# A change to a kernel

A Trainium2 kernel in raw Bass. Each change is traced through the code before it is run; then its result is given, and at the end why.

## The inputs

The reference program's inputs, by name, type and shape:

~~~text
L0_attn_hidden_states: float32 [8, 512, 256]
L0_attn_Wq: float32 [256, 384]
L0_attn_Wk: float32 [256, 384]
L0_attn_Wv: float32 [256, 384]
L0_attn_Wa: float32 [256, 6]
L0_attn_Wb: float32 [256, 6]
L0_attn_Wg: float32 [256, 384]
L0_attn_Wo: float32 [384, 256]
L0_attn_conv_q: float32 [384, 4]
L0_attn_conv_k: float32 [384, 4]
L0_attn_conv_v: float32 [384, 4]
L0_attn_rms_w: float32 [64]
L0_ffn_centroids: float32 [16, 256]
L0_ffn_gate_bias: float32 [16]
L0_ffn_wg_s: float32 [256, 256]
L0_ffn_wu_s: float32 [256, 256]
L0_ffn_wd_s: float32 [256, 256]
L0_ffn_wg: float32 [16, 256, 128]
L0_ffn_wu: float32 [16, 256, 128]
L0_ffn_wd: float32 [16, 128, 256]
L1_attn_W_K: float32 [16, 128, 256]
L1_attn_W_Q: float32 [16, 128, 256]
L1_attn_W_V: float32 [16, 128, 256]
L1_attn_W_O: float32 [256, 2048]
L1_ffn_lut: float32 [16]
L1_ffn_gate_idx: int32 [688, 256]
L1_ffn_up_idx: int32 [688, 256]
L1_ffn_down_idx: int32 [256, 688]
~~~

## The kernel

This version passes the check below. Parts that the changes do not touch are left out, as marked.

~~~python
from contextlib import ExitStack
import math
import numpy as np
import concourse.bass as bass
from concourse import mybir
ALU = mybir.AluOpType
ACT = mybir.ActivationFunctionType
F32 = mybir.dt.float32
F32R = mybir.dt.float32r
BF16 = mybir.dt.bfloat16
I32 = mybir.dt.int32
AX_X = mybir.AxisListType.X
P = 128
NB, T, D = 8, 512, 256
NT = T // P
# ... lines 16 to 23 left out
NH, DH = 16, 128
# ... lines 25 to 58 left out
NG = NB * NH
# ... lines 60 to 67 left out
LN_PARTS = (1, 4, 8, 11, 14)
def two_layer_program(nc, x_in, w0, wab, cw, invf, rmsw, wo0, cent, gbias, wexp, iota16, tri, tileno, wpair, fidx, lut, out):
    ctx = ExitStack()
    with ctx:
# ... lines 72 to 77 left out
        x1 = nc.dram_tensor("x1_between_stages", [NB, T, D], F32, kind="Internal").ap()
        bank = [ctx.enter_context(nc.psum_tensor(f"bank{i}", [P, 512], F32)) for i in range(8)]
# ... lines 80 to 93 left out
        with ExitStack() as first_layer:
# ... lines 95 to 98 left out
            ge_even, go_even = (sa(name, [P, RT, T]) for name in ("ge0", "go0"))
            w8 = [sa(f"w8_{part}", [P, KD, 8, ROW], F32R) for part in ("high", "low")]
            ge_odd, go_odd = (sa(name, [P, RT, T]) for name in ("ge1", "go1"))
            ge, go = [ge_even, ge_odd], [go_even, go_odd]
            ve, vo, sn, cs, al, be = (sa(name, [P, RT, T]) for name in ("ve", "vo", "sn", "cs", "al", "be"))
            sq = [sa(f"sq{i}", [P, 2, T]) for i in range(2)]
            oe, oo = (sa(name, [P, 2, T]) for name in ("oe", "oo"))
            tt = sa("tt", [P, 4, T])
            ang = [sa(f"ang{i}", [P, T]) for i in range(2)]
            turns = [sa(f"turns{i}", [P, T]) for i in range(2)]
            hT2 = [sa(f"hT2_{part}", [P, 2, KD, T], F32R) for part in ("high", "low")]
# ... lines 110 to 113 left out
            hm = sa("hm", [P, 2, KD, T])
# ... lines 115 to 151 left out
        fa2 = [sb(f"fa2_{part}", [P, NM, T], F32R) for part in ("high", "low")]
        with ExitStack() as experts_pass:
# ... lines 154 to 163 left out
            sx("over_scratch", [P, 10 * T])
# ... lines 165 to 170 left out
        h2 = [split(f"h2{i}", [P, KD, T]) for i in range(2)]
        f2 = split("f2", [P, KD, T])
        yg = sb("yg", [P, NT, 2, D])
        q2 = split("q2", [P, T])
        k2 = split("k2", [P, T])
        v2 = [split(f"v2{i}", [P, NT, 2, DH]) for i in range(2)]
        pr = sb("pr", [P, NT, T])
        p2 = split("p2", [P, 3, T])
        q_first, k_first, p_last = (sb(name, [P, P]) for name in ("q_first", "k_first", "p_last"))
        v_last = [sb(f"v_last{i}", [P, 2, DH]) for i in range(2)]
        z2 = split("z2", [P, T])
# ... lines 182 to 184 left out
        fsg = [sb(f"fsg{i}", [P, T]) for i in range(2)]
        ft = [sb(f"ft{i}", [P, T]) for i in range(2)]
# ... lines 187 to 293 left out
        s_ql = sem("q_split")
        s_kh = sem("k_high")
        s_kl = sem("k_split")
        s_vh = sem("v_high")
        s_vl = sem("v_split")
        s_s = sem("scores_bank")
        s_msk = sem("score_masked_bank")
        s_mx = sem("score_max_bank")
        s_e = sem("exps")
        s_t = sem("probs_transposed_bank")
        s_ph = sem("probs_high_bank")
        s_pl = sem("probs_split_bank")
        s_z = sem("z_product")
        s_zh = sem("z_high")
        s_zl = sem("z_split")
        s_o = sem("out_product_bank")
        s_ob = sem("out_product_added")
        s_ri = sem("row_sum_inverted")
        s_fwh = sem("ffn_weights_high")
        s_fw = sem("ffn_weights_split")
        s_fg = sem("ffn_gate_product")
        s_fu = sem("ffn_up_product")
        s_fs = sem("ffn_silu")
        s_fm = sem("ffn_activation")
        s_fh = sem("ffn_activation_high")
        s_fa = sem("ffn_activation_split")
        s_fd = sem("ffn_down_bank")
        s_fadd = sem("ffn_down_added")
        CONST_DMAS, CONST2_DMAS = 4, 11
        block = ctx.enter_context(nc.Block())
        def stored(engine):
            for i in range(4):
                engine.wait_ge(s_yst[i], 16 * NTILE // 8)
        def first_layer_over(engine):
            engine.wait_ge(s_acc, 2 * NU)
            for i in range(2):
                engine.wait_ge(s_sc[i], 16 * 2 * UT * NU // 2)
        def rows(ap):
            return ap.rearrange("(n p) d -> p n d", p=P)
        def row_parts(r):
            if r == SPLIT_ROW:
                return ((slice(0, P), 1, slice(P // 2, ROW)), (slice(0, P // 2), 0, slice(P, ROW)))
# ... lines 336 to 342 stand in the diff
            if i == 0:
                return bank[2][:, 3 * P:4 * P]
# ... lines 345 to 351 stand in the diff
                if u >= 3:
                    sp.wait_ge(s_x1s[u % 3], 32 * (u // 3))
                for ab in range(2):
                    sp.dma_start(xu[u % 3][ab][:], rows(x_in[2 * u + ab, :, :])).then_inc(s_x[u % 3], 16)
            load_unit(0)
            for dst, src in ((w8raw[:, :, 0:6, :], w0), (wabs[:], wab), (cws[:], cw), (invfs[:], invf)):
                sp.dma_start(dst, src).then_inc(s_const, 16)
            for dst, src in ((rmsws[:], rmsw), (wo_all[:], wo0[0:P]), (wo_rest[0:P // 2], wo0[P:ROW]),
                             (wo_rest[P // 2:P], wo0[P:ROW]), (cents[:], cent), (gbiass[:], gbias), (iotas[:], iota16),
                             (before32, tri), (tilenos[:], tileno), (luts[:], lut),
                             (wsh[:], wexp[NEXP:NE].rearrange("e p n -> p e n"))):
                sp.dma_start(dst, src).then_inc(s_const2, 16)
            for u in range(1, 3):
                load_unit(u)
            sp.wait_ge(s_setup, 1)
            sp.wait_ge(s_hl, 4)
            for n in range(NTILE // 8):
                sp.dma_start(xsort[n * 8 * P:(n + 1) * 8 * P, :].rearrange("(t p) d -> p t d", p=P),
                             zero[:].unsqueeze(1).to_broadcast([P, 8, D])).then_inc(s_zero, 16)
            def load_indices(c):
                if c >= 2:
                    sp.wait_ge(s_lidx, c - 1)
                sp.dma_start(fidxs[:, c, :], fidx[c, :, :]).then_inc(s_fidx[c % 2], 16)
            for u in range(NU):
                for ab in range(2):
                    sp.wait_ge(s_acc, 2 * u + ab + 1)
                    sp.dma_start(x1[2 * u + ab, :, :].rearrange("(n p) d -> p n d", p=P), xu[u % 3][ab][:]
                                 ).then_inc(s_x1s[u % 3], 16)
                if u + 3 < NU:
                    load_unit(u + 3)
                if u == NU - 2:
                    sp.wait_ge(s_pv, 12 * NU)
                    sp.wait_ge(s_pg, 12 * NU)
                    for c in range(EARLY_CHUNKS):
                        load_indices(c)
                    sp.wait_ge(s_gm, RT * NU)
                    sp.wait_ge(s_ms, RT * NU)
                    sp.dma_start(wres[:], wexp[0:NEXP].rearrange("e p n -> p e n")).then_inc(s_wres, 16)
            def pair_weights(p, w):
                return ((s_wr[p], wraw[p][:, 0:4 * D], w[:, 0:4 * D]),
                        (s_wrv[p], wraw[p][:, 4 * D:6 * D], w[:, 4 * D:6 * D]),
# ... lines 393 to 428 left out
        def _(pool):
# ... lines 430 to 512 left out
            for g in range(NG):
                if g + 1 < NG:
                    low_out_weights(g + 1, (g + 1) % 2, (g + 1) // 2 % 2)
                if g + 2 < NG:
                    low_qk_weights(g + 2, g % 2, (g + 2) // 2 % 2)
                n = g // 2 + 2
                if g % 2 and n < NG // 2:
# ... lines 520 to 527 left out
        def _(sc):
            sc.wait_ge(s_made2, 4)
            def high(dst, src, done, scale=1.0):
                sc.activation(dst, src, ACT.Copy, scale=scale).then_inc(done, 1)
            def unit_apply(u, which, src, dst, done, ready):
                sc.wait_ge(ready, u + 1)
                for ab in range(2):
# ... lines 535 to 538 left out
                    ins.then_inc(done, 1)
# ... lines 540 to 543 left out
            def tap_angle(u, r):
                sc.wait_ge(s_pv, 12 * u + 4 * r + 1)
                sc.activation(ang[(RT * u + r) % 2][:], bank[0][:], ACT.Copy,
                              scale=cws[:, r % 2, 0, TAPS - 1:TAPS]).then_inc(s_ft, 1)
            def tap_value(u, r):
                if u >= 1:
                    sc.wait_ge(s_scan, RT * (u - 1) + r + 1)
                for j, dst in enumerate((ve, vo)):
                    sc.wait_ge(s_pv, 12 * u + 4 * r + 3 + j)
                    sc.activation(dst[:, r, :], bank[2 + j][:], ACT.Copy,
                                  scale=cws[:, r % 2, 2 + j, TAPS - 1:TAPS]).then_inc(s_ft, 1)
            def whole_turns(u, r):
# ... lines 556 to 559 left out
                sc.activation(turns[n % 2][:], ang[n % 2][:], ACT.Copy, scale=1.0 / TWO_PI, bias=ROUND
                              ).then_inc(s_n1, 1)
                sc.wait_ge(s_n1, n + 1)
                sc.activation(turns[n % 2][:], turns[n % 2][:], ACT.Copy, bias=-ROUND).then_inc(s_n, 1)
# ... lines 564 to 572 left out
            def gates(u, places):
# ... lines 574 to 585 left out
                for p in places:
                    quant, r = GATES[p]
                    if quant >= 6:
                        dst = (al, be)[quant - 6][:, r, :]
                        sc.wait_ge(s_gr, 12 * u + p + 1)
                        sc.activation(dst, dst, ACT.Copy, scale=0.5, bias=0.5).then_inc(s_ab, 1)
# ... lines 592 to 598 left out
            def spread_rms(u):
                sc.wait_ge(s_rr, u + 1)
                sc.activation(rexp[:], ry48[:].unsqueeze(2).to_broadcast([P, NT * RT * 4, PAIRS]), ACT.Copy
# ... lines 602 to 606 left out
            def router_input(u):
                for j in range(4):
                    sc.wait_ge(s_t2, 4 * u + j + 1)
                    sc.activation(hm[:, j // KD, j % KD, :], bank[(6, 7, 4, 5)[j]][:], ACT.Copy).then_inc(s_hm, 1)
# ... lines 611 to 670 left out
                if y + 1 < NU:
                    unit_apply(y + 1, 0, xu[(y + 1) % 3], xn1, s_xn1, s_ln1)
                for n in range(4):
                    shared_silu(x, n)
                if y + 1 < NU:
                    input_high(y + 1)
            x = NU - 1
            for r in range(RT):
                squares(x, r)
            spread_rms(x)
            router_norm(x)
            router_input(x)
            router_exp(x)
            for n in range(4):
                shared_silu(x, n)
            def tile_input(t):
                sc.wait_ge(s_et, t + 1)
                if t >= 2:
                    sc.wait_ge(s_eg, t - 1)
                sc.activation(xT[t % 2][:].rearrange("p k n -> p (k n)"), bank[t % 2][:, 0:D], ACT.Copy
                              ).then_inc(s_ex2, 1)
            def tile_silu(t):
                sc.wait_ge(s_eg, t + 1)
                if t >= 2:
                    sc.wait_ge(s_ea, t - 1)
                sc.activation(esg[t % 2][:], bank[2 + t % 2][:, 0:P], ACT.Silu).then_inc(s_es, 1)
            def tile_turned(t):
                sc.wait_ge(s_eu, t + 1)
                if t >= 2:
                    sc.wait_ge(s_ed, t - 1)
                sc.activation(ehT[t % 2][:], bank[4 + t % 2][:, 0:P], ACT.Copy).then_inc(s_ec, 1)
            def tile_result(t):
                n = t // 2
                sc.wait_ge(s_ed, t + 1)
                if t % 2 == 0 and n >= 4:
                    sc.wait_ge(s_yst[n % 4], 16 * (n // 4))
                sc.activation(ey[n % 4][:, t % 2, :], bank[6 + t % 2][:, 0:D], ACT.Copy).then_inc(s_ey, 1)
            def store_tiles(n):
                sc.wait_ge(s_ey, 2 * n + 2)
                sc.dma_start(ysort[2 * n * P:2 * (n + 1) * P, :].rearrange("(t p) d -> p t d", p=P), ey[n % 4][:]
                             ).then_inc(s_yst[n % 4], 16)
            def layer_norm_high(n, b, dst, bank0):
# ... lines 713 to 722 stand in the diff
            def high_v(c, src):
                sc.wait_ge(s_v, c + 1 + 3 * START)
                n = 2 - c % 2
                if c % 2:
                    sc.activation(v_last[c // 2 % 2][:].rearrange("p h n -> p (h n)"), src[:, D:2 * D], ACT.Copy)
                high(v2[c // 2 % 2][0][:, 2 * (c % 2):2 * (c % 2) + n].rearrange("p t h n -> p (t h n)"),
                     src[:, 0:n * D], s_vh)
            def high_qk_weights(g):
                e, r = g % 2, g // 2 % 2
                sc.wait_ge(s_wr[r], 16 * (g // 4 + 1))
                if g >= 2:
                    sc.wait_ge(s_k, g - 1 + 2 * START)
                high(wqk2[e][0][:].rearrange("p c k n -> p (c k n)"), wraw[r][:, 2 * e * D:2 * (e + 1) * D], s_wqh)
            def high_v_weights(n):
                r = n % 2
                sc.wait_ge(s_wrv[r], 16 * (n // 2 + 1))
                if n >= 2:
                    sc.wait_ge(s_v, 2 * n - 2 + 3 * START)
                high(wv2[r][0][:].rearrange("p k n -> p (k n)"), wraw[r][:, 4 * D:6 * D], s_wvh)
            def high_out_weights(g):
                e, r = g % 2, g // 2 % 2
                sc.wait_ge(s_wro[r], 16 * (g // 4 + 1))
                if g >= 2:
                    sc.wait_ge(s_o, 2 * g - 2 + 3 * START)
                high(wo2[e][0][:], wraw_o[r][:, e, :], s_woh)
            def high_ffn_weights(n):
                if n == 0:
                    sc.wait_ge(s_lut, NB * LUTN)
                high(fw2[0][:, n * FC:(n + 1) * FC], fws[:, n * FC:(n + 1) * FC], s_fwh)
            for t in range(NTILE + 4):
                if t < NTILE:
                    tile_input(t)
                if t >= 5 and t % 2 == 1:
                    store_tiles((t - 5) // 2)
                if 0 <= t - 1 < NTILE:
                    tile_silu(t - 1)
                if 0 <= t - 2 < NTILE:
                    tile_turned(t - 2)
                if 0 <= t - 3 < NTILE:
                    tile_result(t - 3)
                if t == 40:
                    high_qk_weights(0)
                    high_qk_weights(1)
                    high_v_weights(0)
                    high_v_weights(1)
                    high_out_weights(0)
            def softmax(g):
                for n, tiles in enumerate(SCORE_BANKS):
                    sc.wait_ge(s_mx, 3 * g + n + 1)
                    for i in tiles:
                        ins = sc.activation(pr[:, i, 0:(i + 1) * P], score(i), ACT.Exp, scale=-1.0, bias=negmax[:, i:i + 1],
                                            accum_out=rsum[:, i:i + 1])
                ins.then_inc(s_e, 1)
# ... lines 776 to 783 stand in the diff
                high(z2[0][:], bank[0][:], s_zh)
            def silu(b, m):
                sc.wait_ge(s_fg, b * NM + m + 1)
                if b * NM + m >= 2:
                    sc.wait_ge(s_fm, b * NM + m - 1)
                used = slice(0, P if m < NFULL else P // 2)
                sc.activation(fsg[m % 2][used, :], bank[6][used, :], ACT.Silu).then_inc(s_fs, 1)
            def high_unit(b, m):
                sc.wait_ge(s_fm, b * NM + m + 1)
                if m == 0 and b >= 1:
                    sc.wait_ge(s_fd, 2 * b)
                used = slice(0, P if m < NFULL else P // 2)
                high(fa2[0][used, m, :], ft[m % 2][used, :], s_fh)
            def store_out(b):
                sc.wait_ge(s_fadd, 2 * b + 2)
                sc.dma_start(rows(out[b, :, :]), xs[b % 3][:]).then_inc(s_st2[b % 3], 16)
            def head(g):
# ... lines 801 to 813 stand in the diff
                if b > 0 and 0 <= h - H_UNIT < NM:
                    silu(b - 1, h - H_UNIT)
                if b + 1 < NB and h == H_TURN2:
                    layer_norm_high(2, b + 1, h2[(b + 1) % 2], 6)
                if g % 2 and g // 2 + 2 < NG // 2:
                    high_v_weights(g // 2 + 2)
                if g < FFN_PARTS:
                    high_ffn_weights(g)
                high_z(g)
                if b > 0 and h == H_STORE:
# ... lines 824 to 830 stand in the diff
                head(g)
            last = NB - 1
            layer_norm_high(3, last, f2, 6)
            silu(last, 0)
            for m in range(NM):
                if m + 1 < NM:
                    silu(last, m + 1)
                high_unit(last, m)
            store_out(last)
            for i in range(3):
                sc.wait_ge(s_st2[i], 16 * len(range(i, NB, 3)))
        @block.vector
        def _(v):
            v.sem_inc(s_ob, START)
            for state in (fill[0], ntile[0], newest, free_tile, expert_of, zero):
                v.memset(state[:], 0.0)
            v.memset(one16[:], 1.0)
            v.memset(all_bf[:], 1.0).then_inc(s_setup, 1)
            linked = [0]
            def link(ins):
                linked[0] += 1
                ins.then_inc(s_l0, 1)
                v.wait_ge(s_l0, linked[0])
            def rsqrt_seed(y_, a_, n, link):
                link(v.tensor_scalar(y_[:, 0:n].bitcast(I32), a_[:, 0:n].bitcast(I32), -0.5, RSQRT_SEED,
                                     ALU.mult, ALU.add))
            def rsqrt_step(y_, t_, a_, n, link):
                link(v.tensor_tensor(t_[:, 0:n], y_[:, 0:n], y_[:, 0:n], ALU.mult))
                link(v.scalar_tensor_tensor(t_[:, 0:n], t_[:, 0:n], -0.5, a_[:, 0:n], ALU.mult, ALU.mult))
                link(v.scalar_tensor_tensor(y_[:, 0:n], t_[:, 0:n], 1.5, y_[:, 0:n], ALU.add, ALU.mult))
            def rsqrt(y_, t_, a_, n, link):
                rsqrt_seed(y_, a_, n, link)
                for _ in range(3):
                    rsqrt_step(y_, t_, a_, n, link)
            def low(parts, src, done, at=lambda part: part[:], scale=None):
                high_ = at(parts[0]).bitcast(F32)
                if scale is None:
                    v.tensor_tensor(at(parts[1]), src, high_, ALU.subtract).then_inc(done, 1)
                else:
                    v.scalar_tensor_tensor(at(parts[1]), src, scale, high_, ALU.mult, ALU.subtract).then_inc(done, 1)
            def layer_norm_low(n, b, dst, bank0):
                for k in range(KD):
# ... lines 873 to 878 left out
            def unit_norm(which, done):
# ... lines 880 to 887 left out
                v.scalar_tensor_tensor(nb_[:], mv_[:, :, 0], -0.5, ry_[:], ALU.mult, ALU.mult).then_inc(done, 1)
# ... lines 889 to 899 left out
            def conv_rest(dst, src, r, quant, done, count):
                for s in range(1, TAPS):
                    ins = v.scalar_tensor_tensor(dst[:, s:T], src[:, 0:T - s], tap(r, quant, s), dst[:, s:T],
# ... lines 903 to 905 left out
                ins.then_inc(done, 1)
                v.wait_ge(done, count)
# ... lines 908 to 915 left out
            def conv_value(u, r):
                for j, dst in enumerate((ve, vo)):
                    v.wait_ge(s_ft, 9 * u + 3 * r + 2 + j)
                    conv_rest(dst[:, r, :], bank[2 + j], r, 2 + j, s_cb[2 + j], RT * u + r + 1)
            def reduce_angle(u, r):
                n = RT * u + r
                a, n_ = ang[n % 2][:], turns[n % 2][:]
                v.wait_ge(s_n, n + 1)
                link(v.scalar_tensor_tensor(a, n_, -PI_HI, a, ALU.mult, ALU.add))
                link(v.scalar_tensor_tensor(a, n_, -PI_LO, a, ALU.mult, ALU.add))
# ... lines 926 to 982 left out
            def router_weights(u):
                for c, chosen in enumerate((pick, r2)):
# ... lines 985 to 991 left out
            def places(u):
# ... lines 993 to 1011 left out
                for c, chosen in enumerate((pick, r2)):
# ... lines 1013 to 1112 left out
                for n in range(2):
                    shared_product(x, n)
                places(x)
                router_weights(x)
                for n in range(2, 4):
                    shared_product(x, n)
                if y + 1 < NU:
                    input_low(y + 1)
                for ab in range(2):
                    shared_add(x, ab)
            x = NU - 1
            for r in range(RT):
                rotate_scan(x, r)
            unpack_to(sum(EARLY_ENTRIES[:1]))
            rms(x)
            for r in range(RT):
                gated(x, r)
            for ab in range(2):
                unpack_to(sum(EARLY_ENTRIES[:ab + 2]))
                residual(x, ab)
                unit_stats(1, xu[x % 3], ab)
            unit_norm(1, s_ln2)
            unpack_to(sum(EARLY_ENTRIES[:4]))
            router_picks(x)
            shared_product(x, 0)
            places(x)
            router_weights(x)
            for n in range(1, 4):
                shared_product(x, n)
            for ab in range(2):
                shared_add(x, ab)
            v.sem_inc(s_col, 1)
            v.wait_ge(s_rowp, 1)
            v.tensor_copy(expert_row[:], bank[7][0:1, 0:NTILE]).then_inc(s_row, 1)
            def tile_product(t):
                v.wait_ge(s_es, t + 1)
                if t >= 2:
                    v.wait_ge(s_eu, t - 1)
                v.tensor_tensor(eh[t % 2][:], esg[t % 2][:], bank[2 + t % 2][:, P:2 * P], ALU.mult).then_inc(s_ea, 1)
            early = sum(EARLY_ENTRIES)
            unpack_to(early)
            for t in range(NTILE):
# ... lines 1155 to 1163 stand in the diff
                v.wait_ge(s_vh, c + 1)
                n = 2 - c % 2
                low(v2[c // 2 % 2], src[:, 0:n * D], s_vl,
                    lambda part: part[:, 2 * (c % 2):2 * (c % 2) + n].rearrange("p t h n -> p (t h n)"))
            def norm_stats(n, b):
                if n == 2:
                    v.wait_ge(s_mix, 2 * b + 2)
                else:
                    v.wait_ge(s_ob, NH * (b + 1) + START)
                for i in range(NT):
                    ins = v.bn_stats(stats[:, i, :], xs[b % 3][:, i, :])
                ins.then_inc(s_lnc[n], 1)
            def norm_chain(n, b, part):
                done = [LN_PARTS[part]]
                v.wait_ge(s_lnc[n], b * LN_LINKS + done[0])
                def link(ins):
                    done[0] += 1
                    ins.then_inc(s_lnc[n], 1)
                    v.wait_ge(s_lnc[n], b * LN_LINKS + done[0])
                if part == 0:
                    v.tensor_tensor(mv[:, :, 0], stats[:, :, 1], stats[:, :, 4], ALU.add)
                    v.tensor_tensor(rt[:, 0:NT], stats[:, :, 1], stats[:, :, 4], ALU.subtract)
                    link(v.tensor_tensor(mv[:, :, 1], stats[:, :, 2], stats[:, :, 5], ALU.add))
                    v.tensor_scalar(mv[:, :, 0], mv[:, :, 0], 0.5, None, ALU.mult)
                    v.tensor_scalar(mv[:, :, 1], mv[:, :, 1], 1.0 / D, EPS, ALU.mult, ALU.add)
                    link(v.tensor_tensor(rt[:, 0:NT], rt[:, 0:NT], rt[:, 0:NT], ALU.mult))
                    link(v.scalar_tensor_tensor(va[:, 0:NT], rt[:, 0:NT], 0.25, mv[:, :, 1], ALU.mult, ALU.add))
                elif part == 1:
                    rsqrt_seed(ry, va, NT, link)
                    rsqrt_step(ry, rt, va, NT, link)
                else:
                    rsqrt_step(ry, rt, va, NT, link)
                assert done[0] == LN_PARTS[part + 1]
            def norm_chain_whole(n, b):
                for part in range(len(LN_PARTS) - 1):
                    norm_chain(n, b, part)
            def norm_apply(n, b):
                if n == 3:
                    v.wait_ge(s_hTp[2], min(b + 2, NB))
                else:
                    if b >= 2:
                        v.wait_ge(s_hTp[3], b - 1)
# ... lines 1206 to 1209 left out
            def score_max(g):
                for n, tiles in enumerate(SCORE_BANKS):
                    v.wait_ge(s_s, 3 * g + n + 1)
                    for i in tiles:
# ... lines 1214 to 1216 left out
            def low_probs(g):
                for n in range(3):
                    v.wait_ge(s_ph, 3 * g + n + 1)
                    low(p2, bank[2 + n][:, 0:PROB_COLS[n]], s_pl, lambda part: part[:, n, 0:PROB_COLS[n]])
# ... lines 1221 to 1238 left out
                ins.then_inc(s_ob, 1)
            def ffn_product(b, m):
                v.wait_ge(s_fs, b * NM + m + 1)
                if m < NFULL:
                    v.wait_ge(s_fu, b * NFULL + m + 1)
                if b * NM + m >= 2:
                    v.wait_ge(s_fa, b * NM + m - 1)
                if m < NFULL:
                    v.tensor_tensor(ft[m % 2][:], fsg[m % 2][:], bank[7][:], ALU.mult).then_inc(s_fm, 1)
                else:
                    v.tensor_tensor(ft[m % 2][0:P // 2, :], fsg[m % 2][0:P // 2, :], bank[6][P // 2:P, :],
                                    ALU.mult).then_inc(s_fm, 1)
            def ffn_low(b, m):
                v.wait_ge(s_fh, b * NM + m + 1)
                used = slice(0, P if m < NFULL else P // 2)
                if b == 0 and m == NFULL:
                    for part in fa2:
                        v.memset(part[P // 2:P, m, :].bitcast(F32), 0.0)
                low(fa2, ft[m % 2][used, :], s_fa, lambda part: part[used, m, :])
            def ffn_add(b, n):
                v.wait_ge(s_fd, 2 * b + n + 1)
                x2 = xs[b % 3][:, 2 * n:2 * n + 2, :].rearrange("p n d -> p (n d)")
                v.tensor_tensor(x2, bank[6 + n][:], x2, ALU.add).then_inc(s_fadd, 1)
            def head(g):
                b, h = divmod(g, NH)
                score_max(g)
                if g > 0:
                    add_out(g - 1)
                if b > 0:
                    if h == H_STATS3:
                        norm_stats(3, b - 1)
                    if 0 <= h - H_CHAIN3 < 4:
                        norm_chain(3, b - 1, h - H_CHAIN3)
                    if h == H_APPLY3:
                        norm_apply(3, b - 1)
                if b + 1 < NB:
                    if 0 <= h - H_MIX < 2:
                        mix(b + 1, h - H_MIX)
                    if h == H_STATS2:
                        norm_stats(2, b + 1)
                    if 0 <= h - H_CHAIN2 < 4:
                        norm_chain(2, b + 1, h - H_CHAIN2)
# ... lines 1281 to 1290 stand in the diff
                if b > 0:
                    if h == H_TURN3:
                        layer_norm_low(3, b - 1, f2, 6)
                    if 0 <= h - H_UNIT < NM:
                        ffn_product(b - 1, h - H_UNIT)
                    if 0 <= h - H_DOWN < 2:
                        ffn_add(b - 1, h - H_DOWN)
                if b + 1 < NB and h == H_TURN2:
                    layer_norm_low(2, b + 1, h2[(b + 1) % 2], 6)
                low_z(g)
            def mix(b, c):
                if c == 0:
                    v.wait_ge(s_x1[b % 3], 16 * (b // 3 + 1))
                    for i in range(NT):
                        v.wait_ge(s_yg[i], 32 * (b + 1))
                else:
                    v.wait_ge(s_mix, 2 * b + 1)
                for i in range(NT):
                    t = b * NT + i
                    ins = v.scalar_tensor_tensor(xs[b % 3][:, i, :], yg[:, i, c, :], wts[:, t, c:c + 1],
                                                 xs[b % 3][:, i, :], ALU.mult, ALU.add)
                ins.then_inc(s_mix, 1)
            stored(v)
            v.wait_ge(s_x1[0], 16)
            for i in range(NT):
                v.wait_ge(s_yg[i], 32)
                for c in range(2):
                    link(v.scalar_tensor_tensor(xs[0][:, i, :], yg[:, i, c, :], wts[:, i, c:c + 1], xs[0][:, i, :],
                                                ALU.mult, ALU.add))
                ins = v.bn_stats(stats[:, i, :], xs[0][:, i, :])
            ins.then_inc(s_lnc[2], 1)
            v.sem_inc(s_mix, 2)
# ... lines 1323 to 1329 stand in the diff
                head(g)
            last = NB - 1
            add_out(NG - 1)
            norm_stats(3, last)
            norm_chain_whole(3, last)
            norm_apply(3, last)
            layer_norm_low(3, last, f2, 6)
            ffn_product(last, 0)
            for m in range(NM):
                if m + 1 < NM:
                    ffn_product(last, m + 1)
                ffn_low(last, m)
            for n in range(2):
                ffn_add(last, n)
        @block.tensor
        def _(pe):
            mm = pe.matmul
            for s, n in ((s_o, 3), (s_v, 3), (s_k, 2)):
                pe.sem_inc(s, n * START)
            pe.wait_ge(s_made2, 4)
            def mm3(dst, w, x, start, stop):
                mm(dst, w[0], x[0], start=start, stop=False)
                mm(dst, w[0], x[1], start=False, stop=False)
                return mm(dst, w[1], x[0], start=False, stop=stop)
            def parts(pair, at):
                return [at(t) for t in pair]
            def project3(dst, w_at, x):
                for k in range(KD):
                    ins = mm3(dst, [w_at(part, k) for part in range(2)], parts(x, lambda t: t[:, k, :]),
                              k == 0, k == KD - 1)
                return ins
            def unit_turn(u, src, ready, banks, done):
                for ab in range(2):
                    pe.wait_ge(ready, 2 * u + ab + 1)
                    for k in range(KD):
                        for i in range(NT):
                            ins = pe.transpose(bank[banks[ab * KD + k]][:, i * P:(i + 1) * P],
                                               src[ab][:, i, k * P:(k + 1) * P], ident[:])
                        ins.then_inc(done, 1)
            def rows_product(dst, quant, r):
                for at, ab, cols in row_parts(r):
                    for k in range(KD):
                        ins = mm3(dst[at, :], parts(w8, lambda t: t[:, k, quant, cols]),
                                  parts(hT2, lambda t: t[:, ab, k, :]), k == 0, k == KD - 1)
# ... lines 1374 to 1387 left out
            def square_sums(u, r):
# ... lines 1389 to 1392 left out
                for i in range(NT):
                    dst = bank[6][:, (i * RT + r) * 4:(i * RT + r + 1) * 4]
                    mm(dst, sq[n % 2][:, 0, i * P:(i + 1) * P], headsum[:], start=True, stop=False)
                    ins = mm(dst, sq[n % 2][:, 1, i * P:(i + 1) * P], headsum[:], start=False, stop=True)
# ... lines 1397 to 1406 left out
            def out_product(u, ab):
# ... lines 1408 to 1413 left out
                for i in range(NT):
                    for par, src in enumerate((ge[u % 2], go[u % 2])):
                        mm(dst(i), src[:, 2 * ab, i * P:(i + 1) * P], wo_all[:, par, :],
                           start=(i % 2 == 0 and par == 0), stop=False)
                for i in range(NT):
                    for par, src in enumerate((ge[u % 2], go[u % 2])):
                        ins = mm(dst(i), src[half, SPLIT_ROW, i * P:(i + 1) * P], wo_rest[half, par, :], start=False,
# ... lines 1421 to 1425 left out
            def router_logits(u):
                pe.wait_ge(s_hm, 4 * u + 4)
                for i in range(UT):
                    for k in range(KD):
                        ins = mm(bank[6][:, i * NEXP:(i + 1) * NEXP], hm[:, i // NT, k, i % NT * P:(i % NT + 1) * P],
                                 cents[:, k, :], start=(k == 0), stop=(k == KD - 1))
                ins.then_inc(s_lg, 1)
            def shared_gate_up(u, n):
# ... lines 1434 to 1439 left out
                for part, done in ((0, s_sg), (1, s_su)):
                    for k in range(KD):
                        at = k * D + part * P
                        ins = mm(bank[b0 + part][:], wsh[:, e, at:at + P], hm[:, ab, k, :], start=(k == 0),
                                 stop=(k == KD - 1))
                    ins.then_inc(done, 1)
            def router_ranks(u):
# ... lines 1447 to 1450 left out
                mm(bank[0][:, 0:UT * NEXP], before[:], chosen, start=True, stop=False)
                for i in range(1, UT):
                    mm(bank[0][:, i * NEXP:UT * NEXP], all_bf[:], chosen[:, 0:(UT - i) * NEXP], start=False,
                       stop=(i == UT - 1))
                for i in range(UT):
                    ins = mm(bank[0][:, UT * NEXP:(UT + 1) * NEXP], all_bf[:], picks[:, i, :], start=(i == 0),
                             stop=(i == UT - 1))
                ins.then_inc(s_rk, 1)
            def shared_down(u, ab):
                pe.wait_ge(s_sp, 4 * u + 3 + ab)
                for i in range(NT):
                    for e in range(NSHARED):
                        ins = mm(bank[(4, 6)[ab] + i // 2][:, (i % 2) * D:(i % 2 + 1) * D],
# ... lines 1464 to 1541 left out
            mm(bank[7][0:1, 0:NTILE], expert_of[:], ident[:, 0:NTILE], start=True, stop=True).then_inc(s_rowp, 1)
# ... lines 1543 to 1550 left out
            def tile_gate_up(t, e):
                pe.wait_ge(s_ex2, t + 1)
                for k in range(KD):
                    ins = mm(bank[2 + t % 2][:, 0:D], xT[t % 2][:, k, :],
# ... lines 1555 to 1560 left out
            def tile_down(t, e):
# ... lines 1562 to 1564 left out
                mm(bank[6 + t % 2][:, 0:D], ehT[t % 2][:],
# ... lines 1566 to 1586 left out
                if g % NH == 0:
                    pe.wait_ge(s_hTv[2], (g // NH + 1) * KD)
                project3(bank[0][:], lambda part, k: wqk2[e][part][:, 0, k, :], h_).then_inc(s_q, 1)
                project3(bank[1][:], lambda part, k: wqk2[e][part][:, 1, k, :], h_).then_inc(s_k, 1)
            def make_v(c, dst):
                n, half = divmod(c, 2)
                h_ = h2[n // NPAIR % 2]
                pe.wait_ge(s_wv, n + 1)
                if c % NH == 0:
                    pe.wait_ge(s_hTv[2], (c // NH + 1) * KD)
                for i in range(2):
                    for k in range(KD):
                        at = (2 * half + i) * P
                        ins = mm3(dst[:, 2 * i * DH:2 * (i + 1) * DH], parts(h_, lambda t: t[:, k, at:at + P]),
                                  parts(wv2[n % 2], lambda t: t[:, k, :]), k == 0, k == KD - 1)
                ins.then_inc(s_v, 1)
            def turn(n, b):
                pe.wait_ge(s_xn[n], b + 1)
                for k in range(KD):
                    for i in range(NT):
                        ins = pe.transpose(bank[6 + k][:, i * P:(i + 1) * P], xn[:, i, k * P:(k + 1) * P], ident[:])
                ins.then_inc(s_hTp[n], 1)
            def scores(g):
                pe.wait_ge(s_ql, g + 1)
                pe.wait_ge(s_kl, g + 1)
                for tiles in SCORE_BANKS:
                    for i in tiles:
                        if i == 0:
                            ins = mm(score(i), q_first[:], k_first[:], start=True, stop=True)
                        else:
                            ins = mm3(score(i), parts(q2, lambda t: t[:, i * P:(i + 1) * P]),
                                      parts(k2, lambda t: t[:, 0:(i + 1) * P]), True, True)
                    ins.then_inc(s_s, 1)
            def transpose_probs(g):
                pe.wait_ge(s_e, g + 1)
                for tiles in PROB_TILES:
                    for j in tiles:
                        n, c = prob_at(j)
                        for i in range(j, NT):
                            at = c + (i - j) * P
                            ins = pe.transpose(bank[2 + n][:, at:at + P], pr[:, i, j * P:(j + 1) * P], ident[:])
                    ins.then_inc(s_t, 1)
# ... lines 1629 to 1645 stand in the diff
                pe.wait_ge(s_zl, g + 1)
                pe.wait_ge(s_ob, g + START)
                for n in range(2):
                    for i in (2 * n, 2 * n + 1):
                        ins = mm3(bank[6 + n][:, (i % 2) * D:(i % 2 + 1) * D],
                                  parts(z2, lambda t: t[:, i * P:(i + 1) * P]), parts(wo2[g % 2], lambda t: t[:]),
                                  True, True)
                    ins.then_inc(s_o, 1)
            gate, up, rest, down = zip(ffn_weights(0), ffn_weights(1))
            def ffn_unit(b, m):
                if b == 0 and m == 0:
                    pe.wait_ge(s_fw, FFN_PARTS)
                if m == 0:
                    pe.wait_ge(s_hTv[3], (b + 1) * KD)
                if m == NFULL:
                    project3(bank[6][:], lambda part, k: rest[part][:, k, :], f2).then_inc(s_fg, 1)
                    return
                project3(bank[6][:], lambda part, k: gate[part][:, k, m * P:(m + 1) * P], f2).then_inc(s_fg, 1)
                project3(bank[7][:], lambda part, k: up[part][:, k, m * P:(m + 1) * P], f2).then_inc(s_fu, 1)
            def ffn_down(b, n):
                pe.wait_ge(s_fa, (b + 1) * NM)
                for i in (2 * n, 2 * n + 1):
                    for m in range(NM):
                        ins = mm3(bank[6 + n][:, (i % 2) * D:(i % 2 + 1) * D],
                                  parts(fa2, lambda t: t[:, m, i * P:(i + 1) * P]), [w[:, m, :] for w in down],
                                  m == 0, m == NM - 1)
                ins.then_inc(s_fd, 1)
            def extra(g):
                b, h = divmod(g, NH)
                if b > 0:
                    if h == H_TURN3:
                        pe.wait_ge(s_ob, g + START)
                        turn(3, b - 1)
                    if 0 <= h - H_UNIT < NM:
                        pe.wait_ge(s_ob, g + START)
                        ffn_unit(b - 1, h - H_UNIT)
                    if 0 <= h - H_DOWN < 2:
                        pe.wait_ge(s_ob, g + START)
                        ffn_down(b - 1, h - H_DOWN)
                if b + 1 < NB and h == H_TURN2:
                    pe.wait_ge(s_ob, g + START)
                    turn(2, b + 1)
# ... lines 1688 to 1698 left out
            def head(g):
# ... lines 1700 to 1702 left out
                if g + 1 < NG:
                    make_qk(g + 1)
                transpose_probs(g)
                if g + 2 < NG:
# ... lines 1707 to 1709 left out
                if g + 1 < NG:
                    pe.wait_ge(s_ql, g + 2)
                make_z(g)
                if g + 1 < NG:
# ... lines 1714 to 1720 left out
            for g in range(NG):
                head(g)
            last = NB - 1
            project_out(NG - 1)
            pe.wait_ge(s_ob, NG + START)
# ... lines 1726 to 1733 left out
_OUT = (NB, T, D)
def kernel(**inputs):
# ... lines 1736 to 1746 left out
    cq, ck, cv = (a["L0_attn_conv_" + c].T for c in "qkv")
# ... lines 1748 to 1753 left out
    cent = kt(a["L0_ffn_centroids"].T)
# ... lines 1755 to 1775 left out
    fidx = np.concatenate([kt(gi[full].T).reshape(P, -1), kt(ui[full].T).reshape(P, -1), kt(rest.T).reshape(P, -1),
                           padded(di.T, NM * P).reshape(NM, P, D).transpose(1, 0, 2).reshape(P, -1)], 1)
# ... lines 1778 to 1792 left out
~~~

## The check

Each version is built for the chip and then run in the instruction-level simulator with its race detector on. The run must end, and the outputs must be finite and agree with the reference within bounds. A version can fail by a data race, a semaphore race, a deadlock, NaN or inf, wrong values, a read of memory that it has not written, or a refusal by the build. The simulator fills memory that was never written with NaN and refuses most reads of bytes that still belong to an earlier tile. The race detector takes semaphore waits and drains, with what follows from them, as order. Queue order serves between TensorE's matmuls and transposes, except in the row-tile case below; on another engine it does not order a compute instruction's write after an earlier compute instruction's read, whatever the distance. It also counts as data races, when nothing orders them, two engines on one PSUM bank and 32-partition quadrant, reads included; two matmuls from different row tiles of one tiling mode into one bank and quadrant; and two Pool instructions in which different Q7 cores both read or both write the same 16 partitions, the cores being counted from each operand's start partition. A wait on an engine's compute instruction covers its earlier compute instructions. Most reads of SBUF or PSUM bytes last written under another tensor's name are refused, padding included.

## Change 1, to the kernel above

~~~diff
--- before.py
+++ after.py
@@ -336,7 +336,7 @@
             return ((slice(0, P), r // 2, slice(0, P)),)
         GATES = ((4, 0), (5, 0), (4, 1), (5, 1), (4, 2), (5, 2), (6, 0), (7, 0), (6, 1), (7, 1), (6, 2), (7, 2))
         SCORE_BANKS = ((0, 2), (1,), (3,))
-        PROB_TILES = ((0,), (1, 3), (2,))
+        PROB_TILES = ((0,), (1,), (2, 3))
         PROB_COLS = (4 * P, 3 * P, 2 * P)
         LAST = NT - 1
         def score(i):
@@ -345,7 +345,7 @@
             return bank[{2: 2, 1: 3, 3: 4}[i]][:, 0:(i + 1) * P]
         DIAGONALS = (bank[2][:, 2 * P:4 * P], bank[3][:, P:2 * P], bank[4][:, 3 * P:4 * P])
         def prob_at(j):
-            return ((0, 0), (1, 0), (2, 0), (1, 3 * P))[j]
+            return ((0, 0), (1, 0), (2, 0), (2, 2 * P))[j]
         @block.sync
         def _(sp):
             def load_unit(u):
@@ -713,10 +713,11 @@
                 sc.wait_ge(s_hTp[n], b + 1)
                 for k in range(KD):
                     high(dst[0][:, k, :], bank[bank0 + k][:], s_hTa[n])
-            def high_qk(g):
+            def high_q(g):
                 sc.wait_ge(s_q, g + 1)
                 sc.activation(q_first[:], bank[0][:, 0:P], ACT.Copy, scale=SCALE)
                 high(q2[0][:, P:T], bank[0][:, P:T], s_qh, SCALE)
+            def high_k(g):
                 sc.wait_ge(s_k, g + 1 + 2 * START)
                 sc.activation(k_first[:], bank[1][:, 0:P], ACT.Copy)
                 high(k2[0][:], bank[1][:], s_kh)
@@ -776,8 +777,8 @@
             def high_probs(g):
                 for n in range(3):
                     sc.wait_ge(s_t, 3 * g + n + 1)
-                    if LAST in PROB_TILES[n]:
-                        sc.activation(p_last[:], bank[2 + n][:, LAST * P:T], ACT.Copy)
+                    if n == 2:
+                        sc.activation(p_last[:], bank[4][:, 2 * P:3 * P], ACT.Copy)
                     high(p2[0][:, n, 0:PROB_COLS[n]], bank[2 + n][:, 0:PROB_COLS[n]], s_ph)
             def high_z(g):
                 sc.wait_ge(s_z, g + 1)
@@ -801,13 +802,17 @@
                 b, h = divmod(g, NH)
                 softmax(g)
                 if g + 1 < NG:
-                    high_qk(g + 1)
-                    high_out_weights(g + 1)
+                    high_q(g + 1)
+                high_probs(g)
+                if g + 1 < NG:
+                    high_k(g + 1)
                 if b > 0 and H_UNIT < h <= H_UNIT + NM:
                     high_unit(b - 1, h - H_UNIT - 1)
-                high_probs(g)
                 if g + 2 < NG:
                     high_v(g + 2, bank[5][:])
+                if g + 1 < NG:
+                    high_out_weights(g + 1)
+                if g + 2 < NG:
                     high_qk_weights(g + 2)
                 if b > 0 and h == H_TURN3:
                     layer_norm_high(3, b - 1, f2, 6)
@@ -824,7 +829,8 @@
                     store_out(b - 1)
             stored(sc)
             layer_norm_high(2, 0, h2[0], 6)
-            high_qk(0)
+            high_q(0)
+            high_k(0)
             high_v(0, bank[5][:])
             high_v(1, bank[2][:])
             for g in range(NG):
@@ -1155,9 +1161,10 @@
                 tile_product(t)
                 unpack_to(early + (t + 1) * (NB * LUTN - LATE_ENTRIES - early) // NTILE)
             unpack_to(NB * LUTN)
-            def low_qk(g):
+            def low_q(g):
                 v.wait_ge(s_qh, g + 1)
                 low(q2, bank[0][:, P:T], s_ql, lambda part: part[:, P:T], scale=SCALE)
+            def low_k(g):
                 v.wait_ge(s_kh, g + 1)
                 low(k2, bank[1][:], s_kl)
             def low_v(c, src):
@@ -1281,10 +1288,12 @@
                     if h == H_APPLY2:
                         norm_apply(2, b + 1)
                 if g + 1 < NG:
-                    low_qk(g + 1)
+                    low_q(g + 1)
+                low_probs(g)
+                if g + 1 < NG:
+                    low_k(g + 1)
                 if b > 0 and H_UNIT < h <= H_UNIT + NM:
                     ffn_low(b - 1, h - H_UNIT - 1)
-                low_probs(g)
                 invert_sums(g)
                 if g + 2 < NG:
                     low_v(g + 2, bank[5][:])
@@ -1323,7 +1332,8 @@
             norm_chain_whole(2, 0)
             norm_apply(2, 0)
             layer_norm_low(2, 0, h2[0], 6)
-            low_qk(0)
+            low_q(0)
+            low_k(0)
             low_v(0, bank[5][:])
             low_v(1, bank[2][:])
             for g in range(NG):
@@ -1629,17 +1639,16 @@
             def make_z(g):
                 pe.wait_ge(s_vl, 2 * (g // 2) + 2)
                 done = 0
-                for n, tiles in enumerate(PROB_TILES):
+                for n, t_ in ((0, 0), (1, 1), (2, 2), (2, LAST)):
                     pe.wait_ge(s_pl, 3 * g + n + 1)
-                    for t_ in tiles:
-                        n_, c = prob_at(t_)
-                        done += 1
-                        if t_ == LAST:
-                            ins = mm(bank[0][:, t_ * P:T], v_last[g // 2 % 2][:, g % 2, :], p_last[:],
-                                     start=done == 1, stop=done == NT)
-                            continue
-                        ins = mm3(bank[0][:, t_ * P:T], parts(v2[g // 2 % 2], lambda t: t[:, t_, g % 2, :]),
-                                  parts(p2, lambda t: t[:, n_, c:c + T - t_ * P]), done == 1, done == NT)
+                    n_, c = prob_at(t_)
+                    done += 1
+                    if t_ == LAST:
+                        ins = mm(bank[0][:, t_ * P:T], v_last[g // 2 % 2][:, g % 2, :], p_last[:],
+                                 start=done == 1, stop=done == NT)
+                        continue
+                    ins = mm3(bank[0][:, t_ * P:T], parts(v2[g // 2 % 2], lambda t: t[:, t_, g % 2, :]),
+                              parts(p2, lambda t: t[:, n_, c:c + T - t_ * P]), done == 1, done == NT)
                 ins.then_inc(s_z, 1)
             def project_out(g):
                 pe.wait_ge(s_wo, g + 1)
~~~

### Trace

1. Hunks in order.
- `PROB_TILES`: key tile 3 moves from group 1 (`bank[3]`) to group 2 (`bank[4]`); `PROB_COLS` stays (512, 384, 256).
- `prob_at(3)`: from (1, 384) to (2, 256).
- `high_qk` splits into `high_q` (`bank[0]`, `q_first`, `q2[0]`, `s_q`, `s_qh`) and `high_k` (`bank[1]`, `k_first`, `k2[0]`, `s_k`, `s_kh`).
- `high_probs`: `p_last` is copied from `bank[4][:, 256:384]` at n = 2.
- ScalarE `head`: softmax, `high_q`, `high_probs`, `high_k`, `high_unit`, `high_v`, `high_out_weights`, `high_qk_weights`.
- ScalarE prologue: `high_q(0)`, `high_k(0)`.
- `low_qk` splits into `low_q` (`s_qh`, `s_ql`) and `low_k` (`s_kh`, `s_kl`).
- VectorE `head`: `low_q`, `low_probs`, `low_k`, `ffn_low`, `invert_sums`, `low_v`.
- VectorE prologue: `low_q(0)`, `low_k(0)`.
- `make_z`: order becomes tiles 0, 1, 2, 3; tile 3 waits `s_pl >= 3g+3`.

2. Does the new layout fit? With NT = 4, `transpose_probs` writes j = 0 into `bank[2][:, 0:512]`, j = 1 into `bank[3][:, 0:384]`, j = 2 into `bank[4][:, 0:256]`, and j = 3 (i = 3 only, `at = 256`) into `bank[4][:, 256:384]`. The blocks are disjoint and inside 512 columns. Three groups still give three `s_t` increments: 1..3 at g = 0, 193..195 at g = 64, 382..384 at g = 127, matching `s_t >= 3*g+n+1`.

3. Is `p_last` filled correctly? The copy sits after `sc.wait_ge(s_t, 3g+3)`, whose increment rides on the j = 3 transpose, the last of group 2. ScalarE may read PSUM, and both sides are [128, 128] fp32. The reader in `make_z` waits `s_pl >= 3g+3`; `low_probs` waits `s_ph >= 3g+3`, raised by the `high` after the copy, and a wait on that instruction covers the earlier copy. For the overwrite at g+1: the copy waits `s_t >= 3(g+1)+3`, raised by a transpose that follows `make_z(g)` on TensorE, where queue order counts in this check.

4. Do two engines meet on `bank[4]`? VectorE's max on `score(3)` precedes `s_mx >= 3g+3`, the Exp precedes `s_e`, and the transposes wait `s_e >= g+1`. ScalarE's two reads follow `s_t`, and VectorE's `low` of columns 0:256 follows `s_ph >= 3g+3`. `scores(g+1)` rewrites `bank[4]`; its call is in lines 1714 to 1720, left out, under the `if g + 1 < NG:` after `make_z(g)`. `make_z(g)` waits `s_pl >= 3g+3`, which covers both engines' reads, for any call placed there. On `bank[3]` the `p_last` read is simply gone.

5. Does `make_z` accumulate correctly? Tile 0 writes `bank[0][:, 0:512]` with `start=True` on its first matmul. Tiles 1, 2 and 3 add into 128:512, 256:512 and 384:512 without start, and `done == NT` falls on tile 3. The Trainium skill, "PSUM — Partial Sum Buffer", states that a matmul without the first flag adds where the bit is set; tile 0 set all 512 columns. `p2[:, 2, 0:256]` is what `high_probs` and `low_probs` write at n = 2. Only the order of the sum changes.

6. `bank[0]` and `q2`. `make_qk(g+1)` writes q into `bank[0]`; `high_q` waits `s_q >= g+2`, `low_q` waits `s_qh >= g+2`, and `pe.wait_ge(s_ql, g + 2)` stands before `make_z(g)` overwrites the bank. `q_first` and `q2` are rewritten after `s_q >= g+2`; `high_q` follows `softmax(g)`, which waited on `s_mx`, hence on `s_s` for all of `scores(g)`. Both hazards are closed by those waits.

7. `bank[1]` and `k2`, now read later. `high_k(g+1)` waits `s_k >= g+2+2*START`, `low_k` waits `s_kh >= g+2`, and `scores(g+1)` waits `s_kl >= g+2`. The next printed writer of `bank[1]` is `make_qk(g+2)` in the following `head`, and `transpose_probs(g+1)` and `softmax(g+1)` need `scores(g+1)`. The call sites of `scores`, that of `project_out` in `head` and the first lines of `make_qk` are left out. `make_v` uses `bank[5]` in the loop, and `project_out`, `turn` and the FFN use banks 6 and 7. No printed line writes `bank[1]` between `make_qk(g+1)` and `scores(g+1)`.

8. Can the queues deadlock? At g = 0, TensorE runs `make_qk(1)` before `transpose_probs(0)`. ScalarE: `high_q(1)` needs `s_q >= 2`, `high_probs(0)` needs `s_t` 1..3, and `high_k(1)` needs an increment from `make_qk(1)`; all are available. VectorE: `low_q(1)`, `low_probs(0)`, `low_k(1)` follow the same order. `make_z(0)` needs `s_ql >= 2` and `s_pl >= 3`, neither behind `s_z`. `high_unit(b-1, m)` waits `s_fm` from `ffn_product` in the previous VectorE `head`, and `ffn_low` waits on it in matching order. At g = 127 the `g + 1 < NG` branches drop out and `make_z(127)` needs `s_pl >= 384`.

9. `high_out_weights(g+1)`, moved behind `high_v(g+2)`. It waits `s_o >= 2g+3*START`, raised by `project_out(g-1)` when START is 1; START's value is left out. VectorE's `add_out(g-1)` comes before `low_q(g+1)`, so `project_out(g-1)` precedes `make_z(g)`, and it needs only `s_wo >= g`, from the earlier head. The consumer `project_out(g+1)` runs in `head(g+2)` or the epilogue. The Pool order is `low_out_weights(g+1)`, then `low_qk_weights(g+2)`, and ScalarE keeps out-weights before qk-weights. Its guard `s_o` on `wo2[e]` is unchanged.

10. `high_unit` and `ffn_low`, moved later: which order did others draw from their place? `high_unit` writes `fa2[0][:, m]` after `s_fm`, with `s_fd >= 2b` at m = 0. `ffn_low` waits `s_fh`, `ffn_product` guards `ft[m % 2]` with `s_fa`, and `ffn_down` waits `s_fa >= (b+1)*NM`. Each has its own wait. Both touch SBUF only.

11. `low_probs` and `high_probs`, moved earlier: do they lose an order? `high_probs(g)` rewrites `p2[0]`, read by `make_z(g-1)` and by `low_probs(g-1)`. `s_t >= 3g+1` comes from a transpose issued after `make_z(g-1)`, which had waited `s_pl >= 3g`. `low_probs(g)` writes `p2[1]` after `s_ph`, downstream of that same `s_t`. `invert_sums(g)` still follows `low_probs(g)`, whose `s_ph` wait covers the `rsum` writes of `softmax(g)`.

12. Prologue and counts. `high_q(0)`, `high_k(0)`, `low_q(0)`, `low_k(0)` issue the former instructions in the former order. Each of `s_qh`, `s_kh`, `s_ql`, `s_kl`, `s_ph`, `s_pl` keeps one incrementing engine and one sequence, so every wait names one increment. No tensor is added.

13. No fault was found in the printed lines. The riskiest new access is the `p_last` copy from `bank[4][:, 256:384]`, closed on the write side by `sc.wait_ge(s_t, 3 * g + n + 1)` at n = 2 and on the read side by `pe.wait_ge(s_pl, 3 * g + n + 1)` with n = 2. Next is the late read of `bank[1]`, covered by `pe.wait_ge(s_kl, g + 1)` in `scores`. The residual doubt lies in the TensorE `head` lines that are left out. The forecast is a pass.

Verdict before the run: it passes the check (chance of passing: 88 in 100).

### Result

The version passed the check. It also gave the right result on a Trainium2 chip.

## Why change 1 passed

A near version failed with a data race:

~~~text
PsumBankConflict: PSUM bank conflict (core 0): DVE READ(bank3) and the earlier Activation READ(bank3) both use PSUM bank 3, partitions 0-31, and nothing orders them: the earlier instruction is Activation instruction #696 and engine DVE is only synchronized with Activation instructions through #695.
Prior Instruction I-3421 : ACT Activation wait:S[probs_transposed_bank]>=3 out=[dt.float32@p_last_set:[[128, 128], [1, 128]]] in=[dt.float32@bank3_set+384:[[512, 128], [1, 128]], 0, 1, 0] func=ActivationFunctionType.Copy 
[cut]
~~~

From that version to this one:

~~~diff
--- before.py
+++ after.py
@@ -337,5 +337,5 @@
         GATES = ((4, 0), (5, 0), (4, 1), (5, 1), (4, 2), (5, 2), (6, 0), (7, 0), (6, 1), (7, 1), (6, 2), (7, 2))
         SCORE_BANKS = ((0, 2), (1,), (3,))
-        PROB_TILES = ((0,), (1, 3), (2,))
+        PROB_TILES = ((0,), (1,), (2, 3))
         PROB_COLS = (4 * P, 3 * P, 2 * P)
         LAST = NT - 1
@@ -346,5 +346,5 @@
         DIAGONALS = (bank[2][:, 2 * P:4 * P], bank[3][:, P:2 * P], bank[4][:, 3 * P:4 * P])
         def prob_at(j):
-            return ((0, 0), (1, 0), (2, 0), (1, 3 * P))[j]
+            return ((0, 0), (1, 0), (2, 0), (2, 2 * P))[j]
         @block.sync
         def _(sp):
@@ -779,5 +779,5 @@
                     sc.wait_ge(s_t, 3 * g + n + 1)
                     if n == 2:
-                        sc.activation(p_last[:], bank[3][:, LAST * P:T], ACT.Copy)
+                        sc.activation(p_last[:], bank[4][:, 2 * P:3 * P], ACT.Copy)
                     high(p2[0][:, n, 0:PROB_COLS[n]], bank[2 + n][:, 0:PROB_COLS[n]], s_ph)
             def high_z(g):
~~~

The weakest place is the `p_last` copy in `high_probs`, a ScalarE read of a PSUM bank that VectorE also reads in `low_probs`. The deciding rule stands in the check and in the Trainium skill, "PSUM — Partial Sum Buffer": two engines on one bank and quadrant collide when nothing orders them, reads against reads included, even on disjoint columns.

The near version copied `bank[3][:, LAST * P:T]` at `n == 2`. By then `high` at n = 1 had raised `s_ph` to 2 (g = 0), which releases VectorE's `low` on `bank[3][:, 0:384]`. The copy came later on ScalarE, so no wait covered it. The message names it: `probs_transposed_bank>=3`, `p_last`, `bank3_set+384`, with DVE synchronized only through #695. The DVE reader's line is cut, but the copy is #696, so #695 is the `high` at n = 1, and the DVE read of `bank[3]` that its increment releases is that `low`. The original kernel was protected by `if LAST in PROB_TILES[n]`, which placed the copy at n = 1, ahead of the `high` that raises `s_ph` for `bank[3]`.

This version moves key tile 3 to `bank[4][:, 2 * P:3 * P]` through `PROB_TILES` and `prob_at`. The copy follows `sc.wait_ge(s_t, 3 * g + n + 1)` at n = 2 and precedes the `high` on `bank[4]`. In `low_probs`, VectorE reads `bank[4]` only after `v.wait_ge(s_ph, 3 * g + n + 1)` reaches 3g+3, which covers the copy.

The trace in hindsight. Step 4 decided it: ScalarE's two reads of `bank[4]` follow `s_t`, and VectorE's `low` follows `s_ph >= 3g+3`, the order that the near version lacked on `bank[3]`. One clause of step 9 is false: `project_out(g-1)` does not need only `s_wo >= g`, since the printed lines also make it wait for `s_zl >= g` and `s_ob >= g-1+START`; both are raised in earlier heads, so the step's conclusion stands. Step 9's condition on `START` is needless: `pe.sem_inc(s, n * START)` adds 3*START to `s_o` at the outset, so the wait names `project_out(g-1)` for any value. Step 13 ranked the right access as riskiest but cited the `s_t` and `s_pl` waits; against the bank conflict the closing line is the `s_ph` wait in `low_probs`. Steps 4, 7, 8 and 9 rested on left-out lines: the call sites of `scores`, that of `project_out` in `head`, and the opening of `make_qk`. The pass settles those doubts for the checker: no deadlock, and no unordered rewrite of `bank[1]` or `bank[4]`.

To carry over. When a PSUM read is moved or added on ScalarE, check that waits or drains, with what follows from them, order it against VectorE's reads of that same bank and quadrant, as here by standing before the instruction whose increment releases VectorE onto the bank; disjoint columns and read-only access do not remove the conflict.
